# Cross-attention with rotary positions, then layer norm and quantised-weight feed-forward

A Trainium2 kernel in raw Bass, and a series of changes to it. Each change is traced through the code, then its result is given.

The kernel works through 128 items, each a pair of batch rows with one group of four heads, in software-pipelined slots n, where each slot emits one stage each of several items. Instructions are collected in five queues (pe, act, dve, pool, sp); each named compute instruction adds one to its queue's semaphore, each DMA adds 16 to a separate semaphore, and `issue` turns every named dependency that no earlier wait of the queue covers into a `wait_ge` on that count. Weights and context come from SP into a ring of four places in `raw`, from which ACT and Pool make their high and low parts for PE; Pool also gathers the cosine and sine rows through `s_cs`. Scores, transposed softmax weights, values and output projection pass through PSUM, and `acc` holds eight 128-row tiles of the residual sum per half. The last group of each half adds the feed-forward result, and SP stores the rows.

## The inputs

The reference program's inputs, by name, type and shape:

~~~text
x: float32 [32, 64, 512]
ctx_4096: float32 [32, 64, 512]
pos_BxS2: int32 [32, 64]
mask_BxSxS2_ik0: int32 [32, 64, 64]
L0_xattn_Wq: float32 [512, 4096]
L0_xattn_Wk: float32 [512, 1024]
L0_xattn_Wv: float32 [512, 1024]
L0_xattn_Wo: float32 [4096, 512]
L0_ffn_kernel: float32 [512, 512]
L0_ffn_bias: float32 [512]
~~~

## The kernel

This version passes the check below.

~~~python
from contextlib import ExitStack
import numpy as np
import concourse.bass as bass
from concourse import mybir
F32 = mybir.dt.float32
F32R = mybir.dt.float32r
BF16 = mybir.dt.bfloat16
FP16 = mybir.dt.float16
I32 = mybir.dt.int32
U32 = mybir.dt.uint32
U8 = mybir.dt.uint8
ALU = mybir.AluOpType
ACT = mybir.ActivationFunctionType
AX = mybir.AxisListType
HALVES = 2
GROUPS = 8
CHUNKS = 2
STEPS = HALVES * GROUPS * CHUNKS
PAIRS = 4 * STEPS
HALF = 8 * GROUPS
RAW = 4
WO_RING = 6
PROJ = 3
SCALE = float(1.0 / np.sqrt(np.float32(128.0)))
FIRST = -4
class Queue:
    def __init__(self, sem):
        self.sem, self.count, self.items = sem, 0, []
    def add(self, made, fn, *waits):
        self.items.append((fn, waits, made))
class Program:
    def __init__(self):
        self.at = {}
        self.prod = {}
    def done_by(self, queue, name):
        queue.count += 1
        assert name not in self.at, name
        self.at[name] = (queue.sem, queue.count)
    def issue(self, queue, eng):
        seen = {}
        for fn, waits, made in queue.items:
            for name in waits:
                if name is None:
                    continue
                sem, value = self.at[name]
                if seen.get(id(sem), 0) < value:
                    eng.wait_ge(sem, value)
                    seen[id(sem)] = value
            ins = fn(eng)
            if made is not None and ins is not None:
                ins.then_inc(queue.sem, 1)
def group_of(step):
    return (step // CHUNKS) % GROUPS
def build(nc, x, ctxT, pos, mask, wq, wk, wv, wo, fkT, fbias, table, eye, out):
    ctx = ExitStack()
    with ctx:
        def sb(name, shape, dt):
            return ctx.enter_context(nc.sbuf_tensor(name, shape, dt))
        def pb(name, shape):
            return ctx.enter_context(nc.psum_tensor(name, shape, F32))
        def sem(name):
            return ctx.enter_context(nc.semaphore(name))
        XH, XL = sb("XH", [128, 4, 1024], F32R), sb("XL", [128, 4, 1024], F32R)
        CH, CL = sb("CH", [128, 4, 1024], F32R), sb("CL", [128, 4, 1024], F32R)
        acc = sb("acc", [128, 8, 512], F32)
        COS, SIN = sb("COS", [128, 1024], F32), sb("SIN", [128, 1024], F32)
        qT = sb("qT", [128, 2, 8, 4, 64], F32)
        kT = sb("kT", [128, 2, 512], F32)
        VH, VL = sb("VH", [128, 8, 256], F32R), sb("VL", [128, 8, 256], F32R)
        QH, QL = sb("QH", [128, 4, 4, 128], F32R), sb("QL", [128, 4, 4, 128], F32R)
        KH, KL = sb("KH", [128, 4, 128], F32R), sb("KL", [128, 4, 128], F32R)
        UH, UL = sb("UH", [128, 4, 256], F32R), sb("UL", [128, 4, 256], F32R)
        OH, OL = sb("OH", [128, WO_RING, 512], F32R), sb("OL", [128, WO_RING, 512], F32R)
        raw = sb("raw", [128, RAW, 512], F32)
        AH, AL = sb("AH", [128, 2, 4, 128], F32R), sb("AL", [128, 2, 4, 128], F32R)
        t2 = sb("t2", [128, 512], F32)
        sm = sb("sm", [128, 2, 256], F32)
        PH, PL = sb("PH", [128, 256], F32R), sb("PL", [128, 256], F32R)
        ident = sb("ident", [128, 128], F32)
        mk = sb("mk", [128, 8, 128], U8)
        W4 = sb("W4", [128, 4, 512], BF16)
        bias = sb("bias", [128, 512], F32)
        FH, FL = sb("FH", [128, 4, 128], FP16), sb("FL", [128, 4, 128], FP16)
        tiny = sb("tiny", [128, 76], F32)
        st6, mv0, ve0, rs0 = tiny[:, 0:6], tiny[:, 6:8], tiny[:, 8:9], tiny[:, 9:10]
        mhalf, neg = tiny[:, 10:11], tiny[:, 11:12]
        nmx, rsum, rinv = tiny[:, 12:16], tiny[:, 16:20], tiny[:, 20:24]
        idx = tiny[:, 28:44]
        amax, pw = tiny[:, 44:60], tiny[:, 60:76]
        proj = pb("proj", [128, PROJ, 512])
        pS = pb("pS", [128, 512])
        pT = pb("pT", [128, 512])
        pV = pb("pV", [128, 2, 512])
        pO = pb("pO", [128, 512])
        P = Program()
        pe, act, dve, pool, sp = (Queue(sem("s_" + n)) for n in ("pe", "act", "dve", "pool", "sp"))
        names = {id(pe): "pe"}
        def add(queue, made, fn, *waits):
            if made is not None:
                P.done_by(queue, made)
            queue.add(made, fn, *waits)
        def dma(queue, name, dst, src, slot_sem, count, *waits):
            P.at[name] = (slot_sem, count)
            P.prod[(id(queue), len(queue.items))] = [name]
            queue.add(None, lambda e: (e.dma_start(dst, src).then_inc(slot_sem, 16), None)[1], *waits)
        s_eye, s_bias, s_pos = sem("s_eye"), sem("s_bias"), sem("s_pos")
        s_acc = [sem(f"s_acc{j}") for j in range(8)]
        s_out = [sem(f"s_out{j}") for j in range(8)]
        s_raw = [sem(f"s_raw{j}") for j in range(RAW)]
        s_cs = [sem(f"s_cs{j}") for j in range(8)]
        dma(sp, "POS", idx.bitcast(I32), pos, s_pos, 16)
        dma(sp, "X0", acc[:, 0, :], x[0], s_acc[0], 16)
        dma(sp, "EYE", ident[:, :], eye, s_eye, 16)
        for j in range(1, 4):
            dma(sp, f"X{j}", acc[:, j, :], x[j], s_acc[j], 16)
        add(dve, "MHALF", lambda e: e.memset(mhalf, -0.5))
        add(dve, "NEG", lambda e: e.memset(neg, -1.0e9))
        pf, pn = amax, pw
        add(dve, "IX1", lambda e: e.tensor_copy(pf, idx.bitcast(I32)), "POS")
        add(dve, "IX2", lambda e: e.tensor_scalar(pn, pf, 0.0, 512.0, ALU.is_lt, ALU.mult), "IX1")
        add(dve, "IX3", lambda e: e.tensor_tensor(pf, pf, pn, ALU.add), "IX2")
        add(dve, "IX4", lambda e: e.tensor_scalar(pn, pf, 0.0, 511.0, ALU.max, ALU.min), "IX3")
        add(dve, "IDX", lambda e: e.tensor_copy(idx.bitcast(U32), pn), "IX4")
        ring = {"n": 0, "free": [None] * RAW, "sem": [0] * RAW, "gather": [0] * 8}
        def hold(result=None):
            place = ring["n"] % RAW
            ring["n"] += 1
            free = ring["free"][place]
            assert free != "taken", "the ring comes round before the place is released"
            ring["free"][place] = result or "taken"
            return place, free
        def take(name, loads, result=None):
            place, free = hold(result)
            for i, (dst, src) in enumerate(loads(raw[:, place, :])):
                ring["sem"][place] += 16
                dma(sp, f"{name}.{i}" if i + 1 < len(loads(raw[:, place, :])) else name, dst, src,
                    s_raw[place], ring["sem"][place], free)
            return place
        def release(place, result):
            ring["free"][place] = result
        banks = {"n": 0, "free": [None] * PROJ}
        def bank():
            b = banks["n"] % PROJ
            banks["n"] += 1
            return b, banks["free"][b]
        def bank_free(b, result):
            banks["free"][b] = result
        t2_free = {"by": None}
        def split(name, hi, lo, src, view, free):
            place = take(name + ".raw", lambda r: [(view(r), src)])
            r = view(raw[:, place, :])
            add(act, name + ".hi", lambda e: e.copy(hi, r), name + ".raw", *free)
            add(pool, name, lambda e: e.tensor_tensor(lo, r, hi.bitcast(F32), ALU.subtract), name + ".hi")
            release(place, name)
        k4 = lambda r: r.rearrange("p (k d) -> p k d", k=4)
        def w_q(G, h):
            g = G % GROUPS
            split(f"WQ{G}.{h}", QH[:, h], QL[:, h], wq[4 * g + h], k4, [f"QP{4 * (2 * G - 1) + h}"] if G else [])
        def w_k(G):
            split(f"WK{G}", KH[:, :, :], KL[:, :, :], wk[G % GROUPS], k4, [f"KP{2 * G - 1}"] if G else [])
        def w_v(G):
            E = G - G % 2
            c = slice(128 * (G % 2), 128 * (G % 2) + 128)
            split(f"WV{G}", UH[:, :, c], UL[:, :, c], wv[G % GROUPS], k4, [f"VP{2 * E - 3}.3"] if E else [])
        def w_o(G, h):
            J = 4 * G + h
            r = J % WO_RING
            free = [f"OP{8 * ((J - WO_RING) // 4) + 7}"] if J >= WO_RING else []
            split(f"WO{G}.{h}", OH[:, r], OL[:, r], wo[4 * (G % GROUPS) + h], lambda v: v, free)
        def c_tile(s, t):
            T = 8 * (s // 16) + 4 * (s % 2) + t
            c = slice(512 * (s % 2) + 128 * t, 512 * (s % 2) + 128 * t + 128)
            free = [f"KP{s - 2}", f"VP{s - 4}.3"] if s >= 16 else []
            split(f"C{s}.{t}", CH[:, :, c], CL[:, :, c], ctxT[T], k4, free)
        def place_of(tag):
            if tag in ("LN0", "LN1", "LN2", "LN3"):
                T = int(tag[2:])
                return amax[:, 2 * T:2 * T + 2], amax[:, 8 + T:9 + T], amax[:, 12 + T:13 + T]
            return mv0, ve0, rs0
        def statistics(tag, src, factor, *waits):
            mv, ve, rs = place_of(tag)
            add(dve, tag + ".st", lambda e: e.bn_stats(st6, src), *waits)
            add(dve, tag + ".mv", lambda e: e.bn_aggr(mv, st6), tag + ".st")
            add(dve, tag + ".ve", lambda e: e.tensor_scalar(ve, mv[:, 1:2], 1e-5, 1.0 / factor ** 2, ALU.add, ALU.mult),
                tag + ".mv")
            add(pool, tag + ".rs", lambda e: e.tensor_tensor(rs, ve, mhalf, ALU.pow), tag + ".ve", "MHALF")
        def normalise(tag, dst, src, free):
            mv, ve, rs = place_of(tag)
            add(dve, tag + ".xn", lambda e: e.tensor_scalar(dst, src, mv[:, 0:1], rs, ALU.subtract, ALU.mult),
                tag + ".rs", free)
        def turn(tag, src, n, made_by):
            b, free = bank()
            def go(e):
                for k in range(n):
                    i = e.transpose(proj[:, b, 128 * k:128 * k + 128], src[:, 128 * k:128 * k + 128], ident[:, :])
                return i
            add(pe, tag, go, made_by, free, "EYE")
            return b, proj[:, b, 0:128 * n].rearrange("p (k t) -> p k t", k=n)
        def x_tile(s, t):
            j = 4 * (s % 2) + t
            T = 8 * (s // 16) + j
            if s < 16:
                src, here = acc[:, j, :], f"X{T}"
                place, free = hold(f"XT{T}")
            else:
                place, free = take(f"XR{T}", lambda r: [(r, x[T])], f"XT{T}"), None
                src, here = raw[:, place, :], f"XR{T}"
            dst = raw[:, place, :]
            statistics(f"LN{T}", src, 1.0, here)
            yield
            normalise(f"LN{T}", dst, src, free)
            yield
            b, v = turn(f"XT{T}", dst, 4, f"LN{T}.xn")
            c = slice(128 * j, 128 * j + 128)
            free = [f"QP{4 * (s - 2) + 3}"] if s >= 16 else []
            add(act, f"XH{T}", lambda e: e.copy(XH[:, :, c], v), f"XT{T}", *free)
            add(dve, f"XL{T}", lambda e: e.tensor_tensor(XL[:, :, c], v, XH[:, :, c].bitcast(F32), ALU.subtract),
                f"XH{T}")
            bank_free(b, f"XL{T}")
            yield
        def gather(T):
            if T < 8:
                place, free = T % RAW, None
                dst = qT[:, 1].rearrange("p a h t -> p (a h t)")[:, 256 * T:256 * T + 256]
            else:
                place, free = hold(f"CT{T}")
                dst = raw[:, place, 0:256]
            ring["gather"][T % 8] += 16
            s_g = s_cs[T % 8]
            P.at[f"CS{T}"] = (s_g, ring["gather"][T % 8])
            P.prod[(id(pool), len(pool.items))] = [f"CS{T}"]
            pool.add(None, lambda e: (e.indirect_dma_start(
                out=dst, out_offset=None, in_=table,
                in_offset=bass.IndirectOffsetOnAxis(ap=idx[:, T:T + 1].bitcast(U32), axis=0)
            ).then_inc(s_g, 16), None)[1], free, "IDX")
            gathered[T] = place, dst
        gathered = {}
        def rope_tile(s, t):
            j = 4 * (s % 2) + t
            T = 8 * (s // 16) + j
            place, src = gathered[T]
            b, v = turn(f"CT{T}", src, 2, f"CS{T}")
            c = slice(128 * j, 128 * j + 128)
            free = [f"QR{4 * (s - 2) + 3}.t", f"KR{s - 2}.t"] if s >= 16 else []
            add(act, f"COS{T}", lambda e: e.copy(COS[:, c], v[:, 0, :]), f"CT{T}", *free)
            add(act, f"SIN{T}", lambda e: e.copy(SIN[:, c], v[:, 1, :]), f"CT{T}")
            bank_free(b, f"SIN{T}")
        def mask_pair(half, j):
            m = HALF * half + j
            p = 8 * half + j
            place = take(f"MR{m}", lambda r: [
                (r[64 * i:64 * i + 64, 0:128].rearrange("q (b k) -> q b k", b=2).bitcast(I32),
                 mask[2 * p:2 * p + 2].rearrange("b q k -> q b k")) for i in range(2)])
            free = [f"SM{m - 8}"] if half else []
            add(dve, f"MK{m}", lambda e: e.tensor_scalar(mk[:, j, :], raw[:, place, 0:128].bitcast(I32), 0.0, None,
                                                         ALU.is_equal), f"MR{m}", *free)
            release(place, f"MK{m}")
        def three(e, dst, left, right, first=True, last=True):
            n = len(left)
            for k in range(n):
                (lh, ll), (rh, rl) = left[k], right[k]
                e.matmul(dst, lh, rh, start=first and k == 0, stop=False)
                e.matmul(dst, lh, rl, start=False, stop=False)
                i = e.matmul(dst, ll, rh, start=False, stop=last and k == n - 1)
            return i
        def rotate(tag, b, dst, j0, free):
            c = slice(512 * j0, 512 * j0 + 512)
            src = proj[:, b, :]
            add(dve, tag + ".c", lambda e: e.tensor_tensor(
                dst, src.rearrange("p (a t) -> p a t", t=64), COS[:, c].rearrange("p (a t) -> p a t", t=64), ALU.mult),
                *free)
            add(dve, None, lambda e: e.tensor_tensor(t2[0:64, :], src[64:128], SIN[64:128, c], ALU.mult),
                t2_free["by"])
            add(dve, tag + ".t", lambda e: e.tensor_tensor(t2[64:128, :], src[0:64], SIN[0:64, c], ALU.mult))
            bank_free(b, tag + ".t")
            add(pool, tag, lambda e: e.tensor_tensor(
                dst, dst, t2[:, :].rearrange("p (a t) -> p a t", t=64), ALU.add), tag + ".c", tag + ".t")
            t2_free["by"] = tag
        def tiles(s):
            return [8 * (s // 16) + 4 * (s % 2) + t for t in range(4)]
        def project_q(n):
            s, h = n // 4, n % 4
            G = s // 2
            b, free = bank()
            c = slice(512 * (s % 2), 512 * (s % 2) + 512)
            waits = [f"WQ{G}.{h}", free] + ([f"XL{T}" for T in tiles(s)] if h == 0 and s % 16 < 2 else [])
            add(pe, f"QP{n}", lambda e: three(e, proj[:, b, :], [(QH[:, h, k], QL[:, h, k]) for k in range(4)],
                                              [(XH[:, k, c], XL[:, k, c]) for k in range(4)]), *waits)
            need = [f"QP{n}"] + ([f"QK{4 * (s - 2) + 3}"] if s >= 2 else [])
            need += [f"SIN{T}" for T in tiles(s)] if h == 0 and s % 16 < 2 else []
            need += ["CT7"] if s == 1 else []
            rotate(f"QR{n}", b, qT[:, s % 2, :, h, :], s % 2, need)
        def project_k(s):
            G = s // 2
            b, free = bank()
            c = slice(512 * (s % 2), 512 * (s % 2) + 512)
            waits = [f"WK{G}", free] + ([f"C{s}.{t}" for t in range(4)] if s % 16 < 2 else [])
            add(pe, f"KP{s}", lambda e: three(e, proj[:, b, :], [(KH[:, k], KL[:, k]) for k in range(4)],
                                              [(CH[:, k, c], CL[:, k, c]) for k in range(4)]), *waits)
            need = [f"KP{s}"] + ([f"QK{4 * (s - 2) + 3}"] if s >= 2 else [])
            rotate(f"KR{s}", b, kT[:, s % 2, :].rearrange("p (a t) -> p a t", t=64), s % 2, need)
        def project_v(s, t):
            G = s // 2
            b, free = bank()
            j = 4 * (s % 2) + t
            c = slice(128 * j, 128 * j + 128)
            waits = [f"WV{G}", f"WV{G + 1}", f"C{s - s % 16 + s % 2}.{t}", free]
            add(pe, f"VP{s}.{t}", lambda e: three(e, proj[:, b, 0:256], [(CH[:, k, c], CL[:, k, c]) for k in range(4)],
                                                  [(UH[:, k, :], UL[:, k, :]) for k in range(4)]), *waits)
            add(act, f"VH{s}.{t}", lambda e: e.copy(VH[:, j, :], proj[:, b, 0:256]), f"VP{s}.{t}",
                *([f"PV{4 * (s - 2) + t}"] if s >= 2 else []))
            add(dve, f"VL{s}.{t}", lambda e: e.tensor_tensor(VL[:, j, :], proj[:, b, 0:256],
                                                             VH[:, j, :].bitcast(F32), ALU.subtract), f"VH{s}.{t}")
            bank_free(b, f"VL{s}.{t}")
        def scores(m):
            s, p = m // 4, m % 4
            def go(e):
                for hp in range(2):
                    for b in range(2):
                        i = e.matmul(pS[:, 128 * hp + 64 * b:128 * hp + 64 * b + 64],
                                     qT[:, s % 2, 2 * p + b, 2 * hp:2 * hp + 2, :].rearrange("p h t -> p (h t)"),
                                     kT[:, s % 2, 128 * p + 64 * b:128 * p + 64 * b + 64], start=True, stop=True)
                return i
            add(pe, f"QK{m}", go, f"QR{4 * s + 3}", f"KR{s}", f"SC{m - 1}" if m else None)
            v = sm[:, m % 2, :]
            add(act, f"SC{m}", lambda e: e.mul(v, pS[:, 0:256], SCALE), f"QK{m}", f"PT{m - 2}" if m >= 2 else None)
        def soft_max(m):
            v = sm[:, m % 2, :]
            v4 = v.rearrange("p (a k) -> p a k", a=4)
            j = m % 8
            add(dve, f"SM{m}", lambda e: e.copy_predicated(
                v.rearrange("p (h k) -> p h k", h=2), mk[:, j:j + 1, :].broadcast_to([128, 2, 128]),
                neg.unsqueeze(2).broadcast_to([128, 2, 128])), f"SC{m}", "NEG", f"MK{m - m % HALF + j}")
            add(dve, f"MX{m}", lambda e: e.tensor_reduce(nmx, v4, AX.X, ALU.max, negate=True), f"SM{m}")
            add(dve, f"SU{m}", lambda e: e.tensor_tensor(v4, v4, nmx.unsqueeze(2).broadcast_to([128, 4, 64]), ALU.add),
                f"MX{m}")
        def exponent(m):
            v = sm[:, m % 2, :]
            add(act, f"EX{m}", lambda e: e.activation(v, v, ACT.Exp), f"SU{m}")
        def divide(m):
            v4 = sm[:, m % 2, :].rearrange("p (a k) -> p a k", a=4)
            add(dve, f"RS{m}", lambda e: e.tensor_reduce(rsum, v4, AX.X, ALU.add), f"EX{m}")
            add(dve, f"RI{m}", lambda e: e.reciprocal(rinv, rsum), f"RS{m}")
            add(dve, f"PN{m}", lambda e: e.tensor_tensor(v4, v4, rinv.unsqueeze(2).broadcast_to([128, 4, 64]),
                                                         ALU.mult), f"RI{m}")
        def turn_p(m):
            def go(e):
                for hp in range(2):
                    i = e.transpose(pT[:, 128 * hp:128 * hp + 128], sm[:, m % 2, 128 * hp:128 * hp + 128], ident[:, :])
                return i
            add(pe, f"PT{m}", go, f"PN{m}", f"PL{m - 1}" if m else None)
        def turned_p(m):
            add(act, f"PH{m}", lambda e: e.copy(PH[:, :], pT[:, 0:256]), f"PT{m}", f"PV{m - 1}" if m else None)
        def turned_pl(m):
            add(dve, f"PL{m}", lambda e: e.tensor_tensor(PL[:, :], pT[:, 0:256], PH[:, :].bitcast(F32), ALU.subtract),
                f"PH{m}")
        def values(m):
            s, p = m // 4, m % 4
            G = s // 2
            j = 4 * (s % 2) + p
            c = slice(128 * (G % 2), 128 * (G % 2) + 128)
            sv = s - 2 * (G % 2)
            def go(e):
                for n, (a, w) in enumerate(((VH, PH), (VH, PL), (VL, PH))):
                    for b in range(2):
                        r = slice(64 * b, 64 * b + 64)
                        i = e.matmul(pV[:, b, 0:256], a[r, j, c], w[r, :], start=n == 0, stop=n == 2)
                return i
            add(pe, f"PV{m}", go, f"PL{m}", f"VL{sv}.{p}", f"AL{m - 1}" if m else None)
        def attended(m):
            d = AH[:, m % 2].rearrange("p h (b t) -> p b h t", b=2)
            v = pV[:, :, 0:256].rearrange("p b (h t) -> p b h t", h=4)
            add(act, f"AH{m}", lambda e: e.copy(d, v), f"PV{m}", f"OP{m - 2}" if m >= 2 else None)
        def attended_l(m):
            d = AH[:, m % 2].rearrange("p h (b t) -> p b h t", b=2).bitcast(F32)
            o = AL[:, m % 2].rearrange("p h (b t) -> p b h t", b=2)
            v = pV[:, :, 0:256].rearrange("p b (h t) -> p b h t", h=4)
            add(dve, f"AL{m}", lambda e: e.tensor_tensor(o, v, d, ALU.subtract), f"AH{m}")
        def project_o(m):
            G = m // 8
            rs_ = [(4 * G + h) % WO_RING for h in range(4)]
            if m % 8 == 0:
                for h in range(4):
                    add(pe, f"OP{m}" if h == 3 else None, lambda e, h=h: three(
                        e, pO[:, :], [(AH[:, m % 2, h], AL[:, m % 2, h])], [(OH[:, rs_[h]], OL[:, rs_[h]])],
                        h == 0, h == 3), f"AL{m}", f"WO{G}.{h}", f"AC{m - 1}" if m else None)
            else:
                add(pe, f"OP{m}", lambda e: three(e, pO[:, :], [(AH[:, m % 2, h], AL[:, m % 2, h]) for h in range(4)],
                                                  [(OH[:, r], OL[:, r]) for r in rs_]), f"AL{m}", f"AC{m - 1}")
        def accumulate(m):
            j = m % 8
            T = 8 * (m // HALF) + j
            first = m % HALF < 8
            add(dve, f"AC{m}", lambda e: e.tensor_tensor(acc[:, j, :], pO[:, :], acc[:, j, :], ALU.add), f"OP{m}",
                (f"X{T}b" if T in (6, 7) else f"X{T}") if first else f"AC{m - 8}", f"LN{T}.xn" if first and T < 8 else None)
        def ffn_tile(m):
            j = m % 8
            place, free = hold(f"FT{m}")
            dst = raw[:, place, :]
            statistics(f"LF{m}", acc[:, j, :], 1024.0, f"AC{m}")
            yield
            normalise(f"LF{m}", dst, acc[:, j, :], free)
            yield
            b, v = turn(f"FT{m}", dst, 4, f"LF{m}.xn")
            prev = m - 1 if m % 8 else m - HALF + 7
            add(act, f"FH{m}", lambda e: e.copy(FH[:, :, :], v), f"FT{m}", f"FM{prev}" if prev >= 56 else None)
            add(dve, f"FL{m}", lambda e: e.tensor_tensor(FL[:, :, :], v, FH[:, :, :], ALU.subtract), f"FH{m}")
            bank_free(b, f"FL{m}")
            yield
        def ffn(m):
            j = m % 8
            T = 8 * (m // HALF) + j
            b, free = bank()
            def go(e):
                for k in range(4):
                    e.matmul(proj[:, b, :], FH[:, k], W4[:, k], start=k == 0, stop=False)
                    i = e.matmul(proj[:, b, :], FL[:, k], W4[:, k], start=False, stop=k == 3)
                return i
            add(pe, f"FM{m}", go, f"FL{m}", free, *[f"W4.{i}" for i in range(4)])
            add(dve, f"FA{m}", lambda e: e.tensor_tensor(acc[:, j, :], proj[:, b, :], acc[:, j, :], ALU.add), f"FM{m}")
            bank_free(b, f"FA{m}")
            add(dve, f"FB{m}", lambda e: e.tensor_tensor(acc[:, j, :], acc[:, j, :], bias[:, :], ALU.add), f"FA{m}", "BIAS")
            dma(sp, f"OUT{T}", out[T], acc[:, j, :], s_out[j], 16 * (m // HALF + 1), f"FB{m}")
        A, B = acc[:, 6, :], acc[:, 7, :]
        last_quant = {"by": None}
        def quantise(i):
            place = take(f"FK{i}", lambda r: [(r, fkT[i])])
            w = raw[:, place, :]
            w3 = w.rearrange("p (b k) -> p b k", k=32)
            A3 = A.rearrange("p (b k) -> p b k", k=32)
            bc = lambda a: a.unsqueeze(2).broadcast_to([128, 16, 32])
            t = f"Q{i}."
            g16 = tiny[:, 12:28]
            seq = [
                lambda e: e.tensor_reduce(amax, w3, AX.X, ALU.max, apply_absolute_value=True),
                lambda e: e.tensor_scalar(amax, amax, 1e-30, None, ALU.max),
                lambda e: e.tensor_scalar(pw.bitcast(I32)[:, 0:16], amax.bitcast(I32), 0x7F800000, None, ALU.bitwise_and),
                lambda e: e.scalar_tensor_tensor(g16, pw, 1.5, amax, ALU.mult, ALU.is_lt),
                lambda e: e.tensor_scalar(g16, g16, 0.25, 0.25, ALU.mult, ALU.add),
                lambda e: e.tensor_tensor(pw, pw, g16, ALU.mult),
                lambda e: e.tensor_scalar(g16.bitcast(I32), pw.bitcast(I32), -1.0, float(0x7F000000), ALU.mult, ALU.add),
                lambda e: e.tensor_tensor(w3, w3, bc(g16), ALU.mult),
                lambda e: e.tensor_scalar(A.bitcast(I32), w.bitcast(I32), 0x7FFFFFFF, None, ALU.bitwise_and),
                lambda e: e.tensor_scalar(B, A, 5.0, 2.0, ALU.is_gt, ALU.mult),
                lambda e: e.scalar_tensor_tensor(B, A, 3.5, B, ALU.is_gt, ALU.add),
                lambda e: e.scalar_tensor_tensor(B, A, 2.5, B, ALU.is_gt, ALU.add),
                lambda e: e.tensor_scalar(B, B, 2.0, None, ALU.mult),
                lambda e: e.scalar_tensor_tensor(B, A, 1.75, B, ALU.is_gt, ALU.add),
                lambda e: e.scalar_tensor_tensor(B, A, 1.25, B, ALU.is_gt, ALU.add),
                lambda e: e.scalar_tensor_tensor(B, A, 0.75, B, ALU.is_gt, ALU.add),
                lambda e: e.scalar_tensor_tensor(B, A, 0.25, B, ALU.is_gt, ALU.add),
                lambda e: e.tensor_scalar(pw, pw, 0.5 / 1024.0, None, ALU.mult),
                lambda e: e.tensor_tensor(A3, B.rearrange("p (b k) -> p b k", k=32), bc(pw), ALU.mult),
                lambda e: e.scalar_tensor_tensor(B.bitcast(U32), w.bitcast(U32), 0x80000000, A.bitcast(U32),
                                                 ALU.bitwise_and, ALU.bitwise_or),
            ]
            for n, fn in enumerate(seq):
                add(dve, f"{t}{n}", fn, f"{t}{n - 1}" if n else f"FK{i}",
                    *((last_quant["by"], "LN6.xn", "LN7.xn") if n == 0 else ()))
            release(place, f"{t}{len(seq) - 1}")
        def quantised(i):
            t = f"Q{i}."
            b, v = turn(t + "T", B, 4, f"{t}19")
            add(act, f"W4.{i}", lambda e: e.copy(W4[:, :, 128 * i:128 * i + 128], v), t + "T")
            bank_free(b, f"W4.{i}")
            last_quant["by"] = t + "T"
        def load_x(half, j):
            T = 8 * half + j
            again = j in (6, 7)
            waits = [f"OUT{T - 8}"] if half else []
            dma(sp, f"X{T}", acc[:, j, :], x[T], s_acc[j], 16 * (half + 1 + (half and again)), *waits)
        def load_x_again(j):
            dma(sp, f"X{j}b", acc[:, j, :], x[j], s_acc[j], 32, last_quant["by"])
        jobs = {}
        def at(slot, *job):
            jobs.setdefault(max(slot, FIRST), []).append(job)
        for G in range(HALVES * GROUPS):
            for h in range(0 if G else 1, 3):
                at(8 * G - 3 + h, w_q, G, h)
            at(8 * G - 1, w_k, G)
            at(8 * G + 1, w_q, G, 3)
            if G % 2 == 0:
                at(8 * G + 1, w_v, G)
                at(8 * G + 2, w_v, G + 1)
            at(8 * G + 3, w_o, G, 0)
            at(8 * G + 4, w_o, G, 1)
            at(8 * G + 8, w_o, G, 2)
            at(8 * G + 8, w_o, G, 3)
        for half in range(HALVES):
            s = 16 * half
            for t in range(4):
                at(4 * (s - 1) + t if half else (-2, -1, 0, 0)[t], c_tile, s, t)
                at(4 * s + t - (1 if half else 0) + (0 if half else 1), c_tile, s + 1, t)
            for j in range(8):
                at(4 * s + 1 + j if not half else 4 * s - 2 + j, mask_pair, half, j)
        end = PAIRS + 13
        first = [x_tile(0, t) for t in range(4)]
        for t in range(4):
            gather(t)
            next(first[t])
        for t in range(4):
            next(first[t])
        for t in range(4):
            next(first[t])
            if t == 0:
                w_q(0, 0)
        gather(4)
        for t in range(4):
            rope_tile(0, t)
        for n in range(FIRST, end):
            m = n - 5
            if 0 <= n - 9 < PAIRS:
                accumulate(n - 9)
            staged = []
            if 0 <= n - 10 < PAIRS and (n - 10) % HALF >= 56:
                staged.append(ffn_tile(n - 10))
            s = (n + 4) // 4
            if s % 16 < 2 and 0 < s < STEPS:
                staged.append(x_tile(s, (n + 4) % 4))
            if len(staged) == 1:
                next(staged[0])
            early = jobs.get(n, [])
            for job in [q for q in early if q[0] is w_o and q[2] >= 2]:
                job[0](*job[1:])
            if 0 <= n < PAIRS:
                project_q(n)
            if 0 <= m < PAIRS:
                scores(m)
                soft_max(m)
            for i, tile in enumerate(staged):
                if len(staged) > 1:
                    next(tile)
                next(tile)
            if 0 <= m - 1 < PAIRS:
                turn_p(m - 1)
                turned_p(m - 1)
            if 0 <= m < PAIRS:
                exponent(m)
                divide(m)
            if 0 <= m - 2 < PAIRS:
                values(m - 2)
            if 0 <= m - 1 < PAIRS:
                turned_pl(m - 1)
            if 0 <= m - 2 < PAIRS:
                attended(m - 2)
                attended_l(m - 2)
            for job in [q for q in early if not (q[0] is w_o and q[2] >= 2)]:
                job[0](*job[1:])
            s = (n + 4) // 4
            if s % 16 < 2 and 0 < s < STEPS:
                rope_tile(s, (n + 4) % 4)
            s = (n + 5) // 4
            if s % 16 < 2 and 0 < s < STEPS and 8 * (s // 16) + 4 * (s % 2) + (n + 5) % 4 != 4:
                gather(8 * (s // 16) + 4 * (s % 2) + (n + 5) % 4)
            if 0 <= n < PAIRS and n % 4 == 1:
                project_k(n // 4)
            s, t = (n - 3) // 4, (n - 3) % 4
            if 0 <= s < STEPS and group_of(s) % 2 == 0:
                project_v(s, t)
            if 0 <= n - 11 < PAIRS and (n - 11) % HALF >= 56:
                ffn(n - 11)
            for tile in staged:
                next(tile)
            if n in (4, 6, 8, 10):
                quantised((n - 4) // 2)
            if 0 <= n - 8 < PAIRS:
                project_o(n - 8)
            if n == FIRST:
                for j in range(4, 8):
                    load_x(0, j)
                dma(sp, "BIAS", bias[:, :], fbias, s_bias, 16)
            if n in (3, 5, 7, 9):
                quantise((n - 3) // 2)
            if n == 10:
                load_x_again(6)
                load_x_again(7)
            if 62 <= n - 7 < 70:
                load_x(1, n - 7 - 62)
        for T in (8 * (HALVES - 1) + j for j in range(8)):
            sp.add(None, lambda e: None, f"OUT{T}")
        block = ctx.enter_context(nc.Block())
        @block.sync
        def _(eng):
            P.issue(sp, eng)
        @block.tensor
        def _(eng):
            P.issue(pe, eng)
        @block.scalar
        def _(eng):
            P.issue(act, eng)
        @block.vector
        def _(eng):
            P.issue(dve, eng)
        @block.gpsimd
        def _(eng):
            P.issue(pool, eng)
def rope_table():
    inv = (np.float32(1.0) / np.float32(10000.0) ** (np.arange(0, 128, 2, dtype=np.float32) / np.float32(128)))
    f = np.arange(512, dtype=np.float32)[:, None] * inv.astype(np.float32)[None, :]
    c, s = np.cos(f), np.sin(f)
    return np.ascontiguousarray(np.concatenate([c, c, s, -s], axis=1).astype(np.float32))
def kernel(x, ctx_4096, pos_BxS2, mask_BxSxS2_ik0, L0_xattn_Wq, L0_xattn_Wk, L0_xattn_Wv, L0_xattn_Wo,
           L0_ffn_kernel, L0_ffn_bias):
    import concourse.bacc as _bacc
    from concourse.bass_utils import run_bass_kernel_spmd as _run
    nc = _bacc.Bacc("TRN2", target_bir_lowering=False, num_devices=1)
    c = np.ascontiguousarray
    wide = lambda w: c(np.asarray(w).reshape(4, 128, -1, 128).transpose(2, 1, 0, 3))
    arrays = {
        "x": c(np.asarray(x).reshape(16, 128, 512)),
        "ctxT": c(np.asarray(ctx_4096).reshape(16, 128, 4, 128).transpose(0, 3, 2, 1)),
        "pos": c(np.asarray(pos_BxS2).reshape(16, 128).T),
        "mask": c(np.asarray(mask_BxSxS2_ik0)),
        "wq": wide(L0_xattn_Wq),
        "wk": wide(L0_xattn_Wk),
        "wv": wide(L0_xattn_Wv),
        "wo": c(np.asarray(L0_xattn_Wo).reshape(32, 128, 512)),
        "fkT": c(np.asarray(L0_ffn_kernel).T.reshape(4, 128, 512)),
        "fbias": c(np.broadcast_to(np.asarray(L0_ffn_bias)[None, :], (128, 512))),
        "table": rope_table(),
        "eye": np.eye(128, dtype=np.float32),
    }
    aps = [nc.dram_tensor(n, a.shape, mybir.dt.from_np(a.dtype), kind="ExternalInput").ap() for n, a in arrays.items()]
    out = nc.dram_tensor("out", (16, 128, 512), F32, kind="ExternalOutput").ap()
    build(nc, *aps, out)
    r = _run(nc, [arrays], core_ids=[0])
    return np.asarray(r.results[0]["out"]).reshape(32, 64, 512)
~~~

## The check

Each version is built for the chip and then run in the instruction-level simulator with its race detector on. The run must end, and the outputs must be finite and agree with the reference within bounds. A version can fail by a data race (a PSUM bank conflict among them), a semaphore race, a deadlock, NaN or inf, wrong values, a read of memory that it has not written, or a refusal by the build. The simulator fills memory that was never written with NaN and refuses most reads of bytes that still belong to an earlier tile.

## Change 1, to the kernel above

~~~diff
--- before.py
+++ after.py
@@ -107,7 +107,7 @@
         s_acc = [sem(f"s_acc{j}") for j in range(8)]
         s_out = [sem(f"s_out{j}") for j in range(8)]
         s_raw = [sem(f"s_raw{j}") for j in range(RAW)]
-        s_cs = [sem(f"s_cs{j}") for j in range(8)]
+        s_cs = [sem(f"s_cs{j}") for j in range(RAW)]
         dma(sp, "POS", idx.bitcast(I32), pos, s_pos, 16)
         dma(sp, "X0", acc[:, 0, :], x[0], s_acc[0], 16)
         dma(sp, "EYE", ident[:, :], eye, s_eye, 16)
@@ -121,20 +121,14 @@
         add(dve, "IX3", lambda e: e.tensor_tensor(pf, pf, pn, ALU.add), "IX2")
         add(dve, "IX4", lambda e: e.tensor_scalar(pn, pf, 0.0, 511.0, ALU.max, ALU.min), "IX3")
         add(dve, "IDX", lambda e: e.tensor_copy(idx.bitcast(U32), pn), "IX4")
-        ring = {"n": 0, "free": [None] * RAW, "sem": [0] * RAW, "gather": [0] * 8}
-        def hold(result=None):
+        ring = {"n": 0, "free": [None] * RAW, "sem": [0] * RAW, "gather": [0] * RAW}
+        def take(name, loads, *waits):
             place = ring["n"] % RAW
             ring["n"] += 1
-            free = ring["free"][place]
-            assert free != "taken", "the ring comes round before the place is released"
-            ring["free"][place] = result or "taken"
-            return place, free
-        def take(name, loads, result=None):
-            place, free = hold(result)
             for i, (dst, src) in enumerate(loads(raw[:, place, :])):
                 ring["sem"][place] += 16
                 dma(sp, f"{name}.{i}" if i + 1 < len(loads(raw[:, place, :])) else name, dst, src,
-                    s_raw[place], ring["sem"][place], free)
+                    s_raw[place], ring["sem"][place], ring["free"][place], *waits)
             return place
         def release(place, result):
             ring["free"][place] = result
@@ -172,6 +166,10 @@
             c = slice(512 * (s % 2) + 128 * t, 512 * (s % 2) + 128 * t + 128)
             free = [f"KP{s - 2}", f"VP{s - 4}.3"] if s >= 16 else []
             split(f"C{s}.{t}", CH[:, :, c], CL[:, :, c], ctxT[T], k4, free)
+        def hold():
+            place = ring["n"] % RAW
+            ring["n"] += 1
+            return place, ring["free"][place]
         def place_of(tag):
             if tag in ("LN0", "LN1", "LN2", "LN3"):
                 T = int(tag[2:])
@@ -201,9 +199,9 @@
             T = 8 * (s // 16) + j
             if s < 16:
                 src, here = acc[:, j, :], f"X{T}"
-                place, free = hold(f"XT{T}")
+                place, free = hold()
             else:
-                place, free = take(f"XR{T}", lambda r: [(r, x[T])], f"XT{T}"), None
+                place, free = take(f"XR{T}", lambda r: [(r, x[T])]), None
                 src, here = raw[:, place, :], f"XR{T}"
             dst = raw[:, place, :]
             statistics(f"LN{T}", src, 1.0, here)
@@ -211,6 +209,7 @@
             normalise(f"LN{T}", dst, src, free)
             yield
             b, v = turn(f"XT{T}", dst, 4, f"LN{T}.xn")
+            release(place, f"XT{T}")
             c = slice(128 * j, 128 * j + 128)
             free = [f"QP{4 * (s - 2) + 3}"] if s >= 16 else []
             add(act, f"XH{T}", lambda e: e.copy(XH[:, :, c], v), f"XT{T}", *free)
@@ -223,17 +222,19 @@
                 place, free = T % RAW, None
                 dst = qT[:, 1].rearrange("p a h t -> p (a h t)")[:, 256 * T:256 * T + 256]
             else:
-                place, free = hold(f"CT{T}")
+                place, free = hold()
                 dst = raw[:, place, 0:256]
-            ring["gather"][T % 8] += 16
-            s_g = s_cs[T % 8]
-            P.at[f"CS{T}"] = (s_g, ring["gather"][T % 8])
+            ring["gather"][T % RAW] += 16
+            s_g = s_cs[T % RAW]
+            P.at[f"CS{T}"] = (s_g, ring["gather"][T % RAW])
             P.prod[(id(pool), len(pool.items))] = [f"CS{T}"]
             pool.add(None, lambda e: (e.indirect_dma_start(
                 out=dst, out_offset=None, in_=table,
                 in_offset=bass.IndirectOffsetOnAxis(ap=idx[:, T:T + 1].bitcast(U32), axis=0)
             ).then_inc(s_g, 16), None)[1], free, "IDX")
             gathered[T] = place, dst
+            if T >= 8:
+                release(place, f"CT{T}")
         gathered = {}
         def rope_tile(s, t):
             j = 4 * (s % 2) + t
@@ -395,13 +396,14 @@
                 (f"X{T}b" if T in (6, 7) else f"X{T}") if first else f"AC{m - 8}", f"LN{T}.xn" if first and T < 8 else None)
         def ffn_tile(m):
             j = m % 8
-            place, free = hold(f"FT{m}")
+            place, free = hold()
             dst = raw[:, place, :]
             statistics(f"LF{m}", acc[:, j, :], 1024.0, f"AC{m}")
             yield
             normalise(f"LF{m}", dst, acc[:, j, :], free)
             yield
             b, v = turn(f"FT{m}", dst, 4, f"LF{m}.xn")
+            release(place, f"FT{m}")
             prev = m - 1 if m % 8 else m - HALF + 7
             add(act, f"FH{m}", lambda e: e.copy(FH[:, :, :], v), f"FT{m}", f"FM{prev}" if prev >= 56 else None)
             add(dve, f"FL{m}", lambda e: e.tensor_tensor(FL[:, :, :], v, FH[:, :, :], ALU.subtract), f"FH{m}")
~~~

The change cuts s_cs to RAW semaphores and makes hold() and take() stop marking a place as taken, with release called later by each user. Two things are to be checked: whether every place in raw has its current reader recorded by release before the ring hands it out again, and whether each CS{T} wait on s_cs[T % RAW] can be met only after that gather has landed.

`hold()` now records nothing, and `x_tile` calls `release(place, f"XT{T}")` only in its third phase. Counting draws from 0, tile 5 in slot n = 1 is draw 13, place 1. `w_q(0, 3)`, `w_v(0)`, `c_tile(1, 0)` and `mask_pair(0, 0)` are draws 14 to 17, and draw 17 is place 1 again. `ring["free"][1]` still holds C0.1, so the MR0 loads may overwrite tile 5 around LN5.xn and XT5: a data race in `raw`.

That fault is met second. SP issues MR0 behind WQ0.3.raw, which waits for XT4; on PE, XT4 follows CT4, and CT4 waits for CS4. Gather 4 has finished counting by then.

On `s_cs[0]`, CS0 is 16 and CS4 is 32. Gather 4 waits for None and IDX, and WQ0.0 before it on Pool needs from PE only XT0, four steps ahead of CT0. Its increments can arrive while CT0 waits for 16, and a mix of both gathers' increments meets that wait. CT0 is not tied to gather 0's data.

Verdict: it fails with a semaphore race.

Result: the version failed with a semaphore race.

~~~text
SemaphoreRace: Pool (I-12859) increments semaphore 128:s_cs0 from 16 to 32 and is not ordered after PE (I-565)'s wait for it >= 16, which can be met by Pool (I-12837) (incremented it to 16) and also by this update: on hardware the wait may pass after either.
~~~

## Change 2, to the kernel above

~~~diff
--- before.py
+++ after.py
@@ -392,7 +392,7 @@
             T = 8 * (m // HALF) + j
             first = m % HALF < 8
             add(dve, f"AC{m}", lambda e: e.tensor_tensor(acc[:, j, :], pO[:, :], acc[:, j, :], ALU.add), f"OP{m}",
-                (f"X{T}b" if T in (6, 7) else f"X{T}") if first else f"AC{m - 8}", f"LN{T}.xn" if first and T < 8 else None)
+                f"X{T}" if first else f"AC{m - 8}", f"LN{T}.xn" if first and T < 8 else None)
         def ffn_tile(m):
             j = m % 8
             place, free = hold(f"FT{m}")
~~~

The change makes accumulate wait for X{T} on the first use of every acc row, where rows 6 and 7 of the first half waited for X6b and X7b. Two things are to be checked: whether AC6 and AC7 read acc only after the loads of load_x_again have landed, and whether the X14 and X15 waits on s_acc[6] and s_acc[7] count every earlier load of those rows.

AC6 and AC7 now name X6 and X7, the count of 16 that LN6.st and LN7.st already waited for. SP issues X6b and X7b at the end of slot n = 10, and its next load is WO1.0.raw in slot 11. Each moves 128 rows and so runs on 16 SDMA engines. The Trainium skill's page "DMA: Bandwidth & Descriptors" states that an engine takes its ring in order and that its semaphore increment lands only after every earlier write of that engine. The full count of WO1.0.raw therefore stands after both reloads have landed. WO1.0.hi waits for it on ACT; AH6, in slot 13, is behind WO1.0.hi there; AL6 waits for AH6, OP6 for AL6, AC6 for OP6. AC7 follows AC6 on DVE.

In `load_x`, X14 gets 16 * (1 + 1 + 1) = 48 on `s_acc[6]`: X6, X6b and X14. X15 gets 48 on `s_acc[7]` likewise. AC70 and AC71 wait for 48, which takes all three loads of the row.

Verdict: it passes the check.

Result: the version passed the check.

## Change 3, to the kernel above

~~~diff
--- before.py
+++ after.py
@@ -288,7 +288,6 @@
                                               [(XH[:, k, c], XL[:, k, c]) for k in range(4)]), *waits)
             need = [f"QP{n}"] + ([f"QK{4 * (s - 2) + 3}"] if s >= 2 else [])
             need += [f"SIN{T}" for T in tiles(s)] if h == 0 and s % 16 < 2 else []
-            need += ["CT7"] if s == 1 else []
             rotate(f"QR{n}", b, qT[:, s % 2, :, h, :], s % 2, need)
         def project_k(s):
             G = s // 2
@@ -327,6 +326,7 @@
         def soft_max(m):
             v = sm[:, m % 2, :]
             v4 = v.rearrange("p (a k) -> p a k", a=4)
+            i = m % 2
             j = m % 8
             add(dve, f"SM{m}", lambda e: e.copy_predicated(
                 v.rearrange("p (h k) -> p h k", h=2), mk[:, j:j + 1, :].broadcast_to([128, 2, 128]),
~~~

The change drops the CT7 wait from the rotations of step 1 in project_q and adds an unused local i to soft_max. Two things are to be checked: whether the remaining waits of QR4 place its write to qT[:, 1] after the transposes CT0 to CT7 have read the gathered rows there, and whether QR5 to QR7, which carry no SIN waits, are ordered after those reads too.

Gather T below 8 fills columns 256T to 256T + 255 of `qT[:, 1]`, which is `qT[:, 1, T]`, and CT{T} reads it. QR4.c writes head 0, 64 columns in each of the eight blocks. It keeps the waits for QP4 and SIN4 to SIN7. On PE the counts run XT0 to XT3 as 1 to 4, CT0 to CT3 as 5 to 8, CT4 as 10, CT7 as 20 and QP4 as 23, so QR4.c waits for `s_pe` at 23. The Trainium skill's page "TensorE: Matmul & The Clock Gate" states that matmuls complete in program order, hence all eight transposes have read by then. SIN7 itself waits for CT7 as well. The Pool addition QR4 waits for QR4.c.

QR5.c to QR7.c wait for QP5 to QP7, whose `s_pe` counts lie above 23 and so above CT7's 20. They also stand behind QR4.c in the DVE stream, after its waits. In `soft_max` the three operations use `v`, `v4`, `nmx` and `j`; the new `i` feeds none of them. Every rotation's write to `qT[:, 1]` follows the reads.

Verdict: it passes the check.

Result: the version passed the check.
